# A change to a kernel

A Trainium2 kernel in raw Bass. Each change is traced through the code before it is run; then its result is given, and at the end why.

## The inputs

The reference program's inputs, by name, type and shape:

~~~text
L0_attn_hidden_states: float32 [1, 1024, 512]
L0_attn_up_w: float32 [128, 512]
L0_attn_gate_w: float32 [128, 512]
L0_attn_local_point: float32 [128]
L0_attn_local_approx_output: float32 [512, 128]
L0_attn_fuse_weight: float32 [512, 128, 6]
L0_attn_discount_factor: float32 [6]
L0_attn_ffn_gate_w: float32 [1248, 512]
L0_attn_ffn_up_w: float32 [1248, 512]
L0_attn_ffn_down_w: float32 [512, 1248]
L0_ffn_w1: float32 [1792, 512]
L0_ffn_w1_scale: float32 [14, 4]
L0_ffn_w3: float32 [1792, 512]
L0_ffn_w3_scale: float32 [14, 4]
L0_ffn_w2: float32 [512, 1792]
L0_ffn_w2_scale: float32 [4, 14]
L1_attn_Wq: float32 [512, 512]
L1_attn_bq: float32 [512]
L1_attn_Wk: float32 [512, 512]
L1_attn_bk: float32 [512]
L1_attn_Wv: float32 [512, 512]
L1_attn_bv: float32 [512]
L1_attn_Wo: float32 [512, 512]
L1_attn_bo: float32 [512]
L1_ffn_W: float32 [512, 512]
L1_ffn_b: float32 [512]
L1_ffn_Wq: float32 [256, 512]
L1_ffn_Wk: float32 [256, 512]
L1_ffn_A: float32 [8, 16, 512]
L1_ffn_Bm: float32 [8, 512, 16]
L2_ffn_weight: float32 [512, 512]
L2_ffn_bias: float32 [512]
L2_ffn_gate_w: float32 [8, 512]
L2_ffn_in_channel_scale: float32 [8, 512]
L2_ffn_out_channel_scale: float32 [8, 512]
L3_attn_Wq: float32 [4096, 512]
L3_attn_Wk: float32 [1024, 512]
L3_attn_Wv: float32 [1024, 512]
L3_attn_Wo: float32 [512, 4096]
L3_ffn_gate: float32 [8, 16]
L3_ffn_kernel: float32 [512, 512]
L3_ffn_bias: float32 [512]
L3_ffn_lora_A: float32 [16, 32, 512]
L3_ffn_lora_B: float32 [16, 512, 32]
L3_ffn_lora_A_shared: float32 [32, 512]
L3_ffn_lora_B_shared: float32 [512, 32]
~~~

## The kernel

This version passes the check below. Parts that the changes do not touch are left out, as marked.

~~~python
import numpy as np
import concourse.bass as bass
from concourse import mybir
F32 = mybir.dt.float32
F32R = mybir.dt.float32r
ALU = mybir.AluOpType
ACT = mybir.ActivationFunctionType
AX = mybir.AxisListType.X
P = 128
T = 1024
D = 512
TT = T // P
KT = D // P
HT = TT // 2
HALF = T // 2
CHUNK = 3 * D
PA = 2 * D
# ... lines 18 to 54 left out
        for half in halves:
# ... lines 56 to 84 left out
    for c, after in zip(calls, calls[1:] + [None]):
# ... lines 86 to 88 left out
class Chain:
    def __init__(self, eng, sem):
        self.eng, self.sem, self.value = eng, sem, 0
# ... lines 92 to 96 left out
    def link(self, ins):
        self.sig(ins)
        self.wait()
# ... lines 100 to 106 left out
def build(nc, inp, x_in, out, layers=ORDER):
# ... lines 108 to 110 left out
    def sem(name):
        if name not in sems:
            sems[name] = nc.alloc_semaphore(name)
        return sems[name]
# ... lines 115 to 188 left out
    spec = a("spec", [P, 4, HALF])
    sq = a("sq", [P, 4, HALF])
    power_hi = a("power_hi", [P, 2, HALF], F32R)
    power_lo = a("power_lo", [P, 2, HALF], F32R)
    power_sum = a("power_sum", [P, 2, HALF])
    nyq_hi = a("nyq_hi", [P, HALF], F32R)
    nyq_lo = a("nyq_lo", [P, HALF], F32R)
# ... lines 196 to 201 left out
    cross = a("cross", [P, 4, HALF])
    mix = a("mix", [P, 4, HALF])
    mix_hi = a("mix_hi", [P, 4, HALF], F32R)
    mix_lo = a("mix_lo", [P, 4, HALF], F32R)
# ... lines 206 to 269 left out
    Y = nc.alloc_psum_tensor("Y", [P, 4, D], F32)
    W = nc.alloc_psum_tensor("W", [P, 4, D], F32)
    def mm3(o, a_hi, a_lo, b_hi, b_lo, start, stop):
        nc.tensor.matmul(o, a_hi, b_hi, start=start, stop=False)
        nc.tensor.matmul(o, a_lo, b_hi, start=False, stop=False)
        return nc.tensor.matmul(o, a_hi, b_lo, start=False, stop=stop)
# ... lines 276 to 307 left out
        def sem(self, name):
            return sem(f"{self.m.tag}_{name}")
# ... lines 310 to 319 left out
        def row(self, u, q, lo=0, hi=None):
# ... lines 321 to 330 left out
    with nc.Block() as block:
# ... lines 332 to 394 left out
        def _(pool):
            nc.gpsimd.memset(minus_half[:, :], -0.5).then_inc(sem("pool_const"), 1)
            def split_lo(c, slot, sign=False, w_hi=w_hi, w_lo=w_lo, to=None):
                to = slot if to is None else to
                for part, lo, hi in (("a", 0, PA), ("b", PA, CHUNK)):
# ... lines 400 to 403 left out
                    else:
                        nc.gpsimd.tensor_tensor(w_lo[to][:, lo:hi], raw[:, slot, lo:hi], w_hi[to][:, lo:hi].bitcast(F32),
                                                ALU.subtract).then_inc(sem(f"w_lo_{part}"), 1)
# ... lines 407 to 438 left out
            def attention(c):
# ... lines 440 to 449 left out
                def phase(g, qt):
                    ph = Phase(c, g, qt)
                    def pad(u):
# ... lines 453 to 455 left out
                        for v, src in zip(m.v_pad[u % 2], (m.v_hi, m.v_lo)):
                            nc.gpsimd.tensor_tensor(v[:, :, old:old + HD1], m.zero[:, :, :], m.zero[:, :, :], ALU.add)
                            ins = nc.gpsimd.tensor_copy(v[:, 0:ph.nkb, new:new + HD1], src[:, 0:ph.nkb, new:new + HD1].bitcast(F32))
                        ins.then_inc(ph.sem("pad"), 1)
                    def normalise(u, q):
# ... lines 461 to 463 left out
                        nc.gpsimd.tensor_tensor(v, v, m.rinv[:, ph.sum_at(row)].broadcast_to((P, n)), ALU.mult)\
                            .then_inc(ph.sem("norm_pool"), 1)
                    def lo(i):
                        split_lo(ph.chunk + i, (c.cb + i) % 2, w_hi=m.w_hi, w_lo=m.w_lo, to=ph.w_slot(i))
                    if qt == 0:
                        lo(1)
                    if c.kind == ATT3:
                        for t in range(HT):
                            pool.wait_ge(ph.sem("by_sin"), ph.tiles + (t + 1))
                            rot = m.rot[t % 2][:, :, :].rearrange("p h d -> p (h d)")
                            nc.gpsimd.tensor_tensor(rot, rot, m.by_sin[:, :, :].rearrange("p h d -> p (h d)"), ALU.add)\
# ... lines 475 to 505 left out
        def _(act):
            n_scaled = [0]
            def split_hi(c, part, loop=None):
# ... lines 509 to 520 left out
                lo, hi = (0, PA) if part == "a" else (PA, CHUNK)
                nc.scalar.activation(w_hi[slot][:, lo:hi], raw[:, slot, lo:hi], ACT.Sign if sign else ACT.Copy)\
                    .then_inc(sem(f"w_hi_{part}"), 1)
            def turn(n, half):
                for t in range(HT):
                    act.wait_ge(sem("turned"), n * HT + t + 1)
                    nc.scalar.activation(xt_hi[:, :, tok(half, t):tok(half, t) + P],
                                         W[:, t % 2, :].rearrange("p (k q) -> p k q", k=KT), ACT.Copy).then_inc(sem("xt_hi"), 1)
            def gate0_terms(c, ms):
                for m in ms:
                    act.wait_ge(*((sem("term"), ORDERS * c.n + m) if m else (sem("up_copied"), c.n + 1)))
                    kw = {} if m == 0 else dict(scale=coef[:, m - 1:m])
                    nc.scalar.activation(term_hi[m][:, :], term[:, m, :], ACT.Copy if m == 0 else ACT.Identity, **kw)\
                        .then_inc(sem("term_hi"), 1)
            def gated_call(c):
                steps, cb, _ = gated(c)
                if c.kind == GATE0:
                    split_hi(cb, "a")
                    act.wait_ge(sem("w_free_a"), cb)
                    nc.scalar.activation(term[:, 0, :], W[:, 0, :], ACT.Copy).then_inc(sem("up_copied"), 1)
                    gate0_terms(c, [0])
                    split_hi(cb, "b")
                def step(i, j=None):
# ... lines 544 to 546 left out
                    act.wait_ge(sem("w_free_a"), off * 2 + (cb + i + 1))
                    nc.scalar.activation(s_buf[:, p, :], W[:, 2 * p, :], ACT.Silu).then_inc(sem("silu"), 1)
                    act.wait_ge(sem("h"), off * 2 + (c.sb + i + 1))
                    nc.scalar.activation(h_hi[p][:, :], h_buf[:, p, :], ACT.Copy).then_inc(sem("h_hi"), 1)
# ... lines 551 to 569 left out
            def ffn1_call(c):
                cb = c.cb
                split(cb + 1)
                split(cb + 2)
                act.wait_ge(sem("w_free_a"), cb + 2)
                nc.scalar.activation(q_sb[:, :, :], W[:, :, 0:EXP1 * DK1], ACT.Copy).then_inc(sem("q_copied"), 1)
                nc.scalar.activation(h1[:, :, :], Y[:, 0, :].rearrange("p (e r) -> p e r", r=RANK1), ACT.Copy)\
                    .then_inc(sem("h1_copied"), 1)
                split(cb + 3)
                act.wait_ge(sem("score1"), c.n + 1)
                nc.scalar.activation(soft1[:, :, :], score1[:, :, :], ACT.Exp, scale=DK1 ** -0.5).then_inc(sem("exp1"), 1)
                act.wait_ge(sem("wh_turned"), c.n + 1)
                nc.scalar.activation(wht_hi[:, :], W[:, 0, :], ACT.Copy).then_inc(sem("wht_hi"), 1)
                split(cb + 4)
            def ffn2_call(c):
                if c.first:
                    act.wait_ge(sem("aux"), c.aux)
                    nc.scalar.activation(small2_hi[:, :], small2[:, :], ACT.Copy)
                    nc.scalar.activation(chan_hi[0:E2, :], chan[0:E2, :], ACT.Copy).then_inc(sem("chan_hi"), 1)
                split(c.cb + 1)
                act.wait_ge(sem("logit"), c.n + 1)
                nc.scalar.activation(route[:, :, :], logit[:, :, :], ACT.Exp).then_inc(sem("exp2"), 1)
                act.wait_ge(sem("route_turned"), c.n + 1)
                nc.scalar.activation(rt_hi[0:E2, :], W[0:E2, 1, :], ACT.Copy).then_inc(sem("rt_hi"), 1)
                turn(c.ts[1], c.half)
                act.wait_ge(sem("out_scale"), c.n + 1)
                nc.scalar.activation(out_sc[:, :, :], W[:, :, :], ACT.Copy).then_inc(sem("out_sc"), 1)
                split(c.cb + 2)
            def att2_call(c):
                cb = c.cb
# ... lines 600 to 610 stand in the diff
                    nc.scalar.activation(corr[:, t, 0:D], W[:, t, :], ACT.Copy).then_inc(sem("corr"), 1)
                for t in range(HT):
                    act.wait_ge(sem("nmax2"), c.n * HT + t + 1)
# ... lines 614 to 621 stand in the diff
                    split(c.cb + 1)
                    act.wait_ge(sem("gmat"), c.n // 2 + 1)
                    nc.scalar.activation(gmat_hi[:, :], gmat[:, :, :].rearrange("p b r -> p (b r)"), ACT.Copy).then_inc(sem("gmat_hi"), 1)
                    split(c.cb + 2)
                    act.wait_ge(sem("eff"), c.n + 1)
                    nc.scalar.activation(aeff_hi[:, :, :], W[:, :, 0:B3 * R3], ACT.Copy).then_inc(sem("eff_hi"), 1)
                    split(c.cb + 3)
                    act.wait_ge(sem("eff"), c.n + 2)
                    nc.scalar.activation(beff_hi[:, :, :], Y[:, 0:2, :], ACT.Copy).then_inc(sem("eff_hi"), 1)
                split(c.mb + 1)
                act.wait_ge(sem("h3"), c.n + 1)
                nc.scalar.activation(h3_hi[:, :], h3[:, :], ACT.Copy)
                nc.scalar.activation(hs_hi[:, :], W[0:R3, 1, :], ACT.Copy).then_inc(sem("h3_hi"), 1)
                split(c.mb + 2)
            def attention(c):
                m = att[c.kind]
                def phase(g, qt):
                    ph = Phase(c, g, qt)
                    def hi(i):
                        slot = (c.cb + i) % 2
                        for part in "ab":
                            act.wait_ge(sem(f"raw{slot}"), g * (16 * m.ch // 2) + 16 * ((c.cb + i) // 2 + 1))
                            act.wait_ge(sem(f"w_free_{part}"), ph.chunk + (i + 1 - m.ch))
                            lo, hi_ = (0, PA) if part == "a" else (PA, CHUNK)
                            nc.scalar.activation(m.w_hi[ph.w_slot(i)][:, lo:hi_], raw[:, slot, lo:hi_], ACT.Copy)\
                                .then_inc(sem(f"w_hi_{part}"), 1)
                    def project1(t):
                        s, tt = t % 2, qt * HT + t
                        act.wait_ge(ph.sem("qkv"), ph.tiles + (t + 1))
                        for i, dst in ((0, m.q_parts[s][:, :, :, 0, :]), (1, m.k_parts[s][:, :, 0, :, :])):
                            src = m.qkv[:, s, i, :, :].rearrange("p h (one d) -> p h one d", one=1)
                            nc.scalar.activation(dst, src.broadcast_to((P, m.heads, 2, HD1)), ACT.Copy)
                        nc.scalar.activation(m.v_hi[:, tt, :], m.qkv[:, s, 2, :, :].rearrange("p h d -> p (h d)"), ACT.Copy)\
                            .then_inc(ph.sem("parts_hi"), 1)
                    def turned1(t):
                        act.wait_ge(ph.sem("qk_turned"), ph.tiles + (t + 1))
                        nc.scalar.activation(m.q[:, :, t * P:(t + 1) * P], Y[:, 0, :].rearrange("p (h q) -> p h q", q=P), ACT.Copy,
                                             scale=HD1 ** -0.5).then_inc(ph.sem("q_out"), 1)
                    def project3(t):
                        s, tt = t % 2, qt * HT + t
                        act.wait_ge(ph.sem("by_sin"), ph.tiles + (t + 1))
                        nc.scalar.activation(m.v_hi[:, tt, :], W[:, 2 * s + 1, P:2 * P], ACT.Copy).then_inc(ph.sem("v_hi"), 1)
                    def turned3(t):
                        tt = qt * HT + t
                        act.wait_ge(ph.sem("qk_turned"), ph.tiles + (t + 1))
                        nc.scalar.activation(m.q_hi[:, :, t * P:(t + 1) * P], Y[:, 0, :].rearrange("p (h q) -> p h q", q=P), ACT.Copy)
                        nc.scalar.activation(m.k_hi[:, tt * P:(tt + 1) * P], Y[:, 1, 0:P], ACT.Copy, scale=HD3 ** -0.5)\
# ... lines 669 to 677 left out
                    def upper(u, j):
# ... lines 679 to 681 left out
                        nc.scalar.activation(m.pt_hi[s][:, ph.cols(j):HALF], Y[:, s, ph.cols(j):HALF], ACT.Copy).then_inc(ph.sem("pt_hi"), 1)
                    def out(u):
# ... lines 684 to 686 left out
                        nc.scalar.activation(m.o_raw, Y[:, AV, :], ACT.Copy).then_inc(ph.sem("o_out"), 1)
                    def out_hi(u):
                        act.wait_ge(ph.sem("o_out"), ph.units + (u + 1))
                        nc.scalar.activation(m.o_hi[:, u, :], m.o_raw, ACT.Copy).then_inc(ph.sem("o_hi"), 1)
# ... lines 691 to 717 left out
                    else:
                        act.wait_ge(ph.sem("out"), ph.no + 1)
                        nc.scalar.activation(m.o_hi[:, 0, :], m.out[:, :], ACT.Copy).then_inc(ph.sem("o_hi"), 1)
# ... lines 721 to 732 left out
            nc.scalar.activation(ident_r[:, :], ident[:, :], ACT.Copy)
            nc.scalar.activation(mask_r[:, :], mask[:, :], ACT.Copy).then_inc(sem("const_r"), 1)
# ... lines 735 to 743 left out
        def _(dve):
            chain = Chain(dve, sem("dve"))
            xc = [0]
            def measure(half):
                for t in range(HT):
                    ins = nc.vector.bn_stats(stats[:, t, :], x[:, half * HT + t, :])
                chain.link(ins)
                for t in range(HT):
                    ins = nc.vector.bn_aggr(mv[:, t, :], stats[:, t, :])
                chain.link(ins)
                nc.vector.tensor_scalar(var_eps[:, :], mv[:, :, 1], EPS, None, ALU.add).then_inc(sem("var_ready"), 1)
            def turn_in(ln, half):
                dve.wait_ge(sem("rstd"), ln + 1)
                for t in range(HT):
                    nc.vector.tensor_scalar(xn[:, t, :], x[:, half * HT + t, :], mv[:, t, 0:1], rstd[:, t:t + 1],
                                            ALU.subtract, ALU.mult).then_inc(sem("turn_in"), 1)
            def turn(n, half):
                for t in range(HT):
                    dve.wait_ge(sem("xt_hi"), n * HT + t + 1)
                    sl = slice(tok(half, t), tok(half, t) + P)
                    nc.vector.tensor_tensor(xt_lo[:, :, sl], W[:, t % 2, :].rearrange("p (k q) -> p k q", k=KT),
                                            xt_hi[:, :, sl].bitcast(F32), ALU.subtract).then_inc(sem("xt_lo"), 1)
# ... lines 766 to 774 left out
            def scale(n, j=None, of=0):
# ... lines 776 to 780 left out
                nc.vector.tensor_tensor(v, v, sc.broadcast_to((P, 3 * KT, P)), ALU.mult).then_inc(sem("scaled"), 1)
            def residual(half, coef_, name, count):
                dve.wait_ge(sem(name), count)
                for t in range(HT):
                    nc.vector.scalar_tensor_tensor(x[:, half * HT + t, :], Y[:, t, :], coef_, x[:, half * HT + t, :],
                                                   ALU.mult, ALU.add).then_inc(sem("x_ready"), 1)
                    xc[0] += 1
            def term_lo_of(c, ms):
                for m in ms:
                    dve.wait_ge(sem("term_hi"), (ORDERS + 1) * c.n + m + 1)
                    if m == 0:
                        ins = nc.vector.tensor_tensor(term_lo[0][:, :], term[:, 0, :], term_hi[0][:, :].bitcast(F32), ALU.subtract)
                    else:
                        ins = nc.vector.scalar_tensor_tensor(term_lo[m][:, :], term[:, m, :], coef[:, m - 1:m],
                                                             term_hi[m][:, :].bitcast(F32), ALU.mult, ALU.subtract)
                    ins.then_inc(sem("term_lo"), 1)
            def gated_call(c):
                steps, cb, after = gated(c)
                def step(i, j=None):
# ... lines 800 to 802 left out
                    nc.vector.tensor_tensor(h_buf[:, p, :], W[:, 2 * p + 1, :], s_buf[:, p, :], ALU.mult).then_inc(sem("h"), 1)
                    dve.wait_ge(sem("h_hi"), off * 2 + (c.sb + i + 1))
                    nc.vector.tensor_tensor(h_lo[p][:, :], h_buf[:, p, :], h_hi[p][:, :].bitcast(F32), ALU.subtract)\
                        .then_inc(sem("h_lo"), 1)
                def power(m):
                    ins = nc.vector.tensor_tensor(term[:, m, :], term[:, m - 1, :], delta[:, :], ALU.mult)
                    if m == 5:
                        chain.link(ins)
                        ins = nc.vector.tensor_tensor(term[:, m, :], term[:, m, :], near[:, :], ALU.mult)
                    ins.then_inc(sem("term"), 1)
                    dve.wait_ge(sem("term"), ORDERS * c.n + m)
                if c.kind == GATE0:
# ... lines 815 to 817 left out
                    dve.wait_ge(sem("w_free_a"), cb)
                    chain.link(nc.vector.tensor_scalar(delta[:, :], W[:, 1, :], lpoint[:, 0:1], None, ALU.subtract))
                    dve.wait_ge(sem("up_copied"), c.n + 1)
                    chain.link(nc.vector.tensor_scalar(near[:, :], delta[:, :], -THD, None, ALU.is_ge))
                    nc.vector.scalar_tensor_tensor(near[:, :], delta[:, :], THD, near[:, :], ALU.is_le, ALU.mult)\
# ... lines 823 to 826 left out
                    for m in (1, 2):
                        power(m)
                    term_lo_of(c, (1, 2))
                    step(1)
                    for m in (3, 4, 5, 6):
                        power(m)
# ... lines 833 to 851 left out
                residual(c.half, 0.5 if c.kind == FFN0 else 1.0, "w_free_b", cb + steps + after)
            def add_bias(c, bias):
# ... lines 854 to 857 left out
                chain.link(nc.vector.scalar_tensor_tensor(xs, b, 0.5, xs, ALU.mult, ALU.add))
            def over(ap, n):
                return ap.rearrange("p (m one) -> p m one", one=1).broadcast_to((ap.shape[0], ap.shape[1], n))
            def ffn1_call(c):
                add_bias(c, bias1)
                dve.wait_ge(sem("q_copied"), c.n + 1)
                chain.link(nc.vector.tensor_tensor(prod[:, :, :].rearrange("p (t e) d -> p t (e d)", t=HT), W[:, :, EXP1 * DK1:D],
                                                   q_sb[:, :, :], ALU.mult))
                s2 = score1[:, :, :].rearrange("p t e -> p (t e)")
                chain.link(nc.vector.tensor_reduce(s2, prod[:, :, :], AX, ALU.add))
                chain.link(nc.vector.tensor_reduce(top1[:, :], score1[:, :, :], AX, ALU.max))
                nc.vector.tensor_tensor(score1[:, :, :], score1[:, :, :], over(top1[:, :], EXP1), ALU.subtract).then_inc(sem("score1"), 1)
                dve.wait_ge(sem("exp1"), c.n + 1)
                chain.link(nc.vector.tensor_reduce(top1[:, :], soft1[:, :, :], AX, ALU.add))
                chain.link(nc.vector.reciprocal(top1[:, :], top1[:, :]))
                chain.link(nc.vector.tensor_tensor(soft1[:, :, :], soft1[:, :, :], over(top1[:, :], EXP1), ALU.mult))
                dve.wait_ge(sem("h1_copied"), c.n + 1)
                nc.vector.tensor_tensor(wh[:, :, :], h1[:, :, :], over(soft1[:, :, :].rearrange("p t e -> p (t e)"), RANK1), ALU.mult)\
                    .then_inc(sem("wh"), 1)
                dve.wait_ge(sem("wht_hi"), c.n + 1)
                nc.vector.tensor_tensor(wht_lo[:, :], W[:, 0, :], wht_hi[:, :].bitcast(F32), ALU.subtract).then_inc(sem("wht_lo"), 1)
                prepare(c)
                residual(c.half, 0.5, "w_free_a", c.cb + 4)
            def ffn2_call(c):
                add_bias(c, bias2)
                if c.first:
                    dve.wait_ge(sem("chan_hi"), c.n // 2 + 1)
                    nc.vector.tensor_tensor(small2_lo[:, :], small2[:, :], small2_hi[:, :].bitcast(F32), ALU.subtract)
                    nc.vector.tensor_tensor(chan_lo[0:E2, :], chan[0:E2, :], chan_hi[0:E2, :].bitcast(F32), ALU.subtract)\
                        .then_inc(sem("chan_lo"), 1)
                dve.wait_ge(sem("logits"), c.n + 1)
                lg = W[:, 0, 0:HT * E2].rearrange("p (t e) -> p t e", e=E2)
                chain.link(nc.vector.tensor_reduce(top2[:, :], lg, AX, ALU.max))
                nc.vector.tensor_tensor(logit[:, :, :], lg, over(top2[:, :], E2), ALU.subtract).then_inc(sem("logit"), 1)
                dve.wait_ge(sem("exp2"), c.n + 1)
                chain.link(nc.vector.tensor_reduce(top2[:, :], route[:, :, :], AX, ALU.add))
                chain.link(nc.vector.reciprocal(top2[:, :], top2[:, :]))
                nc.vector.tensor_tensor(route[:, :, :], route[:, :, :], over(top2[:, :], E2), ALU.mult).then_inc(sem("route"), 1)
                dve.wait_ge(sem("rt_hi"), c.n + 1)
                nc.vector.tensor_tensor(rt_lo[0:E2, :], W[0:E2, 1, :], rt_hi[0:E2, :].bitcast(F32), ALU.subtract).then_inc(sem("rt_lo"), 1)
                for t in range(HT):
                    dve.wait_ge(sem("in_scale"), c.n * HT + t + 1)
                    nc.vector.tensor_tensor(xn[:, t, :], W[:, t, :], xn[:, t, :], ALU.mult).then_inc(sem("turn_in"), 1)
                turn(c.ts[1], c.half)
                prepare(c)
                dve.wait_ge(sem("out_sc"), c.n + 1)
                dve.wait_ge(sem("w_free_a"), c.cb + 2)
                for t in range(HT):
                    ins = nc.vector.tensor_tensor(scaled_y[:, t, :], Y[:, t, :], out_sc[:, t, :], ALU.mult)
                chain.link(ins)
                for t in range(HT):
                    xs = x[:, c.half * HT + t, :]
                    nc.vector.scalar_tensor_tensor(xs, scaled_y[:, t, :], 0.5, xs, ALU.mult, ALU.add).then_inc(sem("x_ready"), 1)
                    xc[0] += 1
# ... lines 912 to 924 stand in the diff
                    nc.vector.tensor_scalar(nmax2[:, t:t + 1], top8[:, t, 0:1], -1.0, None, ALU.mult).then_inc(sem("nmax2"), 1)
                    chain.link(nc.vector.memset(top8[:, t, TOPK:8], NONE))
                    chain.sig(nc.vector.match_replace(marked[:, t, 0:D + 2], top8[:, t, :], corr[:, t, 0:D + 2], BIG))
                chain.wait()
                for t in range(HT):
                    dve.wait_ge(sem("ex2"), c.n * HT + t + 1)
                    ins = nc.vector.scalar_tensor_tensor(ex2[:, t, :], marked[:, t, 0:D], BIG, ex2[:, t, :], ALU.is_equal, ALU.mult,
                                                         accum_out=sum2[:, t:t + 1])
                    chain.sig(ins)
                chain.wait()
                chain.link(nc.vector.reciprocal(sum2[:, :], sum2[:, :]))
                for t in range(HT):
# ... lines 937 to 951 stand in the diff
                add_bias(c, bias3)
                if c.first:
                    g = over(gate_rep[:, :], R3)
                    r = same_rank[:, :].rearrange("p (one r) -> p one r", one=1).broadcast_to((P, 4 * B3, R3))
                    nc.vector.tensor_tensor(gmat[:, :, :], g, r, ALU.mult).then_inc(sem("gmat"), 1)
                    dve.wait_ge(sem("gmat_hi"), c.n // 2 + 1)
                    nc.vector.tensor_tensor(gmat_lo[:, :], gmat[:, :, :].rearrange("p b r -> p (b r)"), gmat_hi[:, :].bitcast(F32),
                                            ALU.subtract).then_inc(sem("gmat_lo"), 1)
                    dve.wait_ge(sem("eff_hi"), c.n + 1)
                    nc.vector.tensor_tensor(aeff_lo[:, :, :], W[:, :, 0:B3 * R3], aeff_hi[:, :, :].bitcast(F32), ALU.subtract)\
                        .then_inc(sem("eff_lo"), 1)
                    dve.wait_ge(sem("eff_hi"), c.n + 2)
                    nc.vector.tensor_tensor(beff_lo[:, :, :], Y[:, 0:2, :], beff_hi[:, :, :].bitcast(F32), ALU.subtract)\
                        .then_inc(sem("eff_lo"), 1)
                dve.wait_ge(sem("down3"), c.n + 1)
                nc.vector.tensor_tensor(h3[:, :], W[:, 0, :], own_block[:, :], ALU.mult).then_inc(sem("h3"), 1)
                dve.wait_ge(sem("h3_hi"), c.n + 1)
                nc.vector.tensor_tensor(h3_lo[:, :], h3[:, :], h3_hi[:, :].bitcast(F32), ALU.subtract)
                nc.vector.tensor_tensor(hs_lo[:, :], W[0:R3, 1, :], hs_hi[:, :].bitcast(F32), ALU.subtract).then_inc(sem("h3_lo"), 1)
                prepare(c)
                residual(c.half, 0.5, "w_free_b", c.mb + 2)
            def attention(c):
                m = att[c.kind]
                if c.kind == ATT1:
                    dve.wait_ge(sem("aux"), c.aux)
                    b = m.bias_o[:, :].rearrange("p (one d) -> p one d", one=1).broadcast_to((P, TT, D))
                    dve.wait_ge(sem("turn_in"), (c.ts[1] + 1) * HT)
                    chain.link(nc.vector.tensor_tensor(x[:, :, :], x[:, :, :], b, ALU.add))
                else:
                    dve.wait_ge(sem("aux"), c.aux)
                def phase(g, qt):
# ... lines 983 to 985 left out
                    def project1(t):
# ... lines 987 to 991 left out
                        nc.vector.tensor_tensor(qkv, W[:, 2 * s, 0:n], b, ALU.add).then_inc(ph.sem("qkv"), 1)
                        dve.wait_ge(ph.sem("parts_hi"), ph.tiles + (t + 1))
                        for i, hi, dst in ((0, m.q_parts[s][:, :, :, 0, :], m.q_parts[s][:, :, :, 1, :]),
                                           (1, m.k_parts[s][:, :, 0, :, :], m.k_parts[s][:, :, 1, :, :])):
                            src = m.qkv[:, s, i, :, :].rearrange("p h (one d) -> p h one d", one=1)
                            nc.vector.tensor_tensor(dst, src.broadcast_to((P, m.heads, 2, HD1)), hi.bitcast(F32), ALU.subtract)
                        nc.vector.tensor_tensor(m.v_lo[:, tt, :], m.qkv[:, s, 2, :, :].rearrange("p h d -> p (h d)"),
                                                m.v_hi[:, tt, :].bitcast(F32), ALU.subtract).then_inc(ph.sem("v_lo"), 1)
                    def turned1(t):
                        tt = qt * HT + t
                        dve.wait_ge(ph.sem("qk_turned"), ph.tiles + (t + 1))
                        nc.vector.tensor_copy(m.k[:, :, tt * P:(tt + 1) * P], Y[:, 1, :].rearrange("p (h q) -> p h q", q=P))\
                            .then_inc(ph.sem("k_out"), 1)
                    def project3(t):
# ... lines 1006 to 1015 left out
                        nc.vector.tensor_tensor(m.rot[s][:, :, :].rearrange("p h (two d) -> p (h two) d", two=2), qk.rearrange("p (h d) -> p h d", d=HD3 // 2),
                                                cos.broadcast_to((P, 2 * H, HD3 // 2)), ALU.mult)
                        nc.vector.scalar_tensor_tensor(out2[:, :, 0, :], pair[:, :, 1, :], -1.0, sin, ALU.mult, ALU.mult)
                        nc.vector.tensor_tensor(out2[:, :, 1, :], pair[:, :, 0, :], sin, ALU.mult).then_inc(ph.sem("by_sin"), 1)
                        dve.wait_ge(ph.sem("v_hi"), ph.tiles + (t + 1))
                        nc.vector.tensor_tensor(m.v_lo[:, tt, :], W[:, 2 * s + 1, P:2 * P], m.v_hi[:, tt, :].bitcast(F32), ALU.subtract)\
                            .then_inc(ph.sem("v_lo"), 1)
                    def turned3(t):
# ... lines 1024 to 1026 left out
                        nc.vector.tensor_tensor(m.q_lo[:, :, q], Y[:, 0, :].rearrange("p (h q) -> p h q", q=P),
                                                m.q_hi[:, :, q].bitcast(F32), ALU.subtract)
                        nc.vector.scalar_tensor_tensor(m.k_lo[:, kk], Y[:, 1, 0:P], HD3 ** -0.5, m.k_hi[:, kk].bitcast(F32),
                                                       ALU.mult, ALU.subtract).then_inc(ph.sem("k_out"), 1)
# ... lines 1031 to 1035 left out
                    def inverse(row):
# ... lines 1037 to 1039 left out
                        if qt == 0 or row < HT:
                            dve.wait_ge(ph.sem("rinv"), ph.rows + (row + 1))
                            v = ph.row(row // HT, row % HT)
                            nc.vector.tensor_scalar(v, v, inv, None, ALU.mult).then_inc(ph.sem("norm_dve"), 1)
                    def lower(u, j):
# ... lines 1045 to 1048 left out
                        nc.vector.tensor_tensor(m.pt_lo[s][:, q], Y[:, s, q], m.pt_hi[s][:, q].bitcast(F32), ALU.subtract)\
                            .then_inc(ph.sem("pt_lo"), 1)
                    def out_lo(u):
# ... lines 1052 to 1054 left out
                        nc.vector.tensor_tensor(m.o_lo[:, i, :], src, m.o_hi[:, i, :].bitcast(F32), ALU.subtract)\
# ... lines 1056 to 1086 left out
                    if c.kind == ATT1:
                        dve.wait_ge(ph.sem("av"), ph.units + m.heads)
                        nc.vector.tensor_tensor(m.out[:, :], Y[:, AV, :], m.out[:, :], ALU.mult).then_inc(ph.sem("out"), 1)
                        dve.wait_ge(ph.sem("out"), ph.no + 1)
                    out_lo(m.heads - 1)
                    for t in range(HT):
                        dve.wait_ge(ph.sem("wo"), ph.no * HT + (t + 1))
                        xs = x[:, qt * HT + t, :]
                        nc.vector.tensor_tensor(xs, Y[:, 2 + t % 2, :], xs, ALU.add).then_inc(sem("x_ready"), 1)
# ... lines 1096 to 1122 left out
        def _(pe):
# ... lines 1124 to 1132 left out
            def xt(half, k, lo=0, hi=HALF):
                return (xt_hi[:, k, half * HALF + lo:half * HALF + hi], xt_lo[:, k, half * HALF + lo:half * HALF + hi])
# ... lines 1135 to 1137 left out
            def gated_call(c):
                steps, cb, after = gated(c)
                def up(i, j=None):
# ... lines 1141 to 1147 left out
                    for g in range(2):
                        for k in range(KT):
                            w = slice((g * KT + k) * P, (g * KT + k + 1) * P)
                            ins = mm3(W[:, 2 * p + g, :], w_hi[s][:, w], w_lo[s][:, w], *xt(c.half, k), k == 0, k == KT - 1)
                    ins.then_inc(sem("w_free_a"), 1)
                def down(i, j=None):
# ... lines 1154 to 1157 left out
                    last = i == steps - 1 and not after and j is None
                    for t in range(HT):
                        q = slice(t * P, (t + 1) * P)
                        ins = mm3(Y[:, t, :], h_hi[p][:, q], h_lo[p][:, q], w_hi[s][:, PA:CHUNK], w_lo[s][:, PA:CHUNK],
                                  i == 0 and c.kind == FFN0, last)
                    ins.then_inc(sem("w_free_b"), 1)
                def terms(chunk, lo, m, start, stop, signal):
                    s = chunk % 2
                    pe.wait_ge(sem("term_lo"), (ORDERS + 1) * c.n + m + 1)
                    for t in range(HT):
                        q = slice(t * P, (t + 1) * P)
                        ins = mm3(Y[:, t, :], term_hi[m][:, q], term_lo[m][:, q], w_hi[s][:, lo:lo + D], w_lo[s][:, lo:lo + D],
# ... lines 1170 to 1172 left out
                if c.kind == GATE0:
                    s = (cb - 1) % 2
                    pe.wait_ge(sem("w_lo_a"), cb)
                    for g in range(2):
                        for k in range(KT):
                            w = slice((g * KT + k) * P, (g * KT + k + 1) * P)
                            ins = mm3(W[:, g, :], w_hi[s][:, w], w_lo[s][:, w], *xt(c.half, k), k == 0, k == KT - 1)
                    ins.then_inc(sem("w_free_a"), 1)
                up(0)
                y_free(c)
                if c.kind == GATE0:
                    pe.wait_ge(sem("w_lo_b"), cb)
                    terms(cb - 1, PA, 0, True, False, "w_free_b")
# ... lines 1186 to 1192 left out
                if c.kind == GATE0:
                    for q in range(2):
# ... lines 1195 to 1197 left out
                        terms(chunk, D, 3 * q + 2, False, False, "w_free_a")
                        pe.wait_ge(sem("w_lo_b"), chunk + 1)
                        terms(chunk, PA, 3 * q + 3, False, q == 1, "w_free_b")
            def parts(chunk, lo, hi, rows=P):
                s = chunk % 2
                return w_hi[s][0:rows, lo:hi], w_lo[s][0:rows, lo:hi]
# ... lines 1204 to 1207 left out
            def ffn1_call(c):
                cb = c.cb
                for chunk, part, ks in ((cb, "a", (0, 1)), (cb, "b", (2,)), (cb + 1, "a", (3,))):
                    ready(chunk, part)
                    for t in range(HT):
                        for k in ks:
                            lo = PA if part == "b" else (k % 3) * D
                            ins = mm3(W[:, t, :], *xt(c.half, k, *blk(t)), *parts(chunk, lo, lo + D), k == 0, k == 3)
# ... lines 1216 to 1218 left out
                for t in range(HT):
                    for k in range(KT):
                        ins = mm3(Y[:, 0, t * P:(t + 1) * P], *xt(c.half, k, *blk(t)), *parts(cb + 1, D + k * P, D + (k + 1) * P),
                                  k == 0, k == KT - 1)
                ins.then_inc(sem("w_free_a"), 1)
                for chunk, part, ks in ((cb + 1, "b", (0,)), (cb + 2, "a", (1, 2)), (cb + 2, "b", (3,))):
                    ready(chunk, part)
                    for t in (1, 2, 3, 0):
                        if chunk == cb + 1 and t == 0:
                            pe.wait_ge(sem("h1_copied"), c.n + 1)
                        for k in ks:
                            lo = PA if part == "b" else (k - 1) * D
                            ins = mm3(Y[:, t, :], *xt(c.half, k, *blk(t)), *parts(chunk, lo, lo + D), k == 0, False)
# ... lines 1232 to 1239 left out
                for t in range(HT):
                    lo, hi = blk(t)
                    ins = mm3(Y[:, t, :], wht_hi[:, lo:hi], wht_lo[:, lo:hi], *parts(cb + 3, 0, D), False, True)
                ins.then_inc(sem("w_free_a"), 1)
                pe.wait_ge(sem("w_free_b"), cb + 3)
                pe.sem_inc(sem("w_free_b"), 1)
            def ffn2_call(c):
                pe.wait_ge(sem("chan_lo"), c.n // 2 + 1)
                for t in range(HT):
                    for k in range(KT):
                        w = slice(k * E2, (k + 1) * E2)
                        ins = mm3(W[:, 0, t * E2:(t + 1) * E2], *xt(c.half, k, *blk(t)), small2_hi[:, w], small2_lo[:, w],
                                  k == 0, k == KT - 1)
                ins.then_inc(sem("logits"), 1)
                pe.wait_ge(sem("route"), c.n + 1)
                for t in range(HT):
                    ins = nc.tensor.transpose(W[0:E2, 1, t * P:(t + 1) * P], route[:, t, :], ident[:, :])
                ins.then_inc(sem("route_turned"), 1)
                pe.wait_ge(sem("rt_lo"), c.n + 1)
                for t in range(HT):
                    lo, hi = blk(t)
                    mm3(W[:, t, :], rt_hi[0:E2, lo:hi], rt_lo[0:E2, lo:hi], chan_hi[0:E2, 0:D], chan_lo[0:E2, 0:D], True, True)\
                        .then_inc(sem("in_scale"), 1)
                turn(c.ts[1])
                for t in range(HT):
                    lo, hi = blk(t)
                    ins = mm3(W[:, t, :], rt_hi[0:E2, lo:hi], rt_lo[0:E2, lo:hi], chan_hi[0:E2, D:], chan_lo[0:E2, D:], True, True)
                ins.then_inc(sem("out_scale"), 1)
                y_free(c)
                for chunk, part, ks in ((c.cb, "a", (0, 1)), (c.cb, "b", (2,)), (c.cb + 1, "a", (3,))):
                    ready(chunk, part)
                    for t in range(HT):
                        for k in ks:
                            lo = PA if part == "b" else (k % 3) * D
                            x_hi, x_lo = xt(c.half, k, *blk(t))
                            w = w_hi[chunk % 2][:, lo:lo + D]
                            nc.tensor.matmul(Y[:, t, :], x_hi, w, start=k == 0, stop=False)
                            ins = nc.tensor.matmul(Y[:, t, :], x_lo, w, start=False, stop=k == 3)
                    ins.then_inc(sem(f"w_free_{part}"), 1)
                pe.wait_ge(sem("w_free_b"), c.cb + 1)
                pe.sem_inc(sem("w_free_b"), 1)
                pe.wait_ge(sem("out_sc"), c.n + 1)
            def att2_call(c):
                cb = c.cb
                def transform(pieces, last):
                    for k, (chunk, part, lo, signal) in enumerate(pieces):
                        ready(chunk, part)
                        for f in range(4):
                            ins = mm3(Y[:, f, :], *parts(chunk, lo + f * P, lo + (f + 1) * P), *xt(c.half, k), k == 0, k == 3)
                        if signal:
                            ins.then_inc(sem(signal), 1)
# ... lines 1291 to 1299 stand in the diff
                    ins.then_inc(sem(f"w_free_{part}"), 1)
                ready(cb + 2, "a")
                for t in range(HT):
                    q = slice(*blk(t))
                    ins = mm3(W[:, t, :], nyq_hi[0:1, q], nyq_lo[0:1, q], *parts(cb + 2, 0, D, 1), False, True)
                ins.then_inc(sem("correlated"), 1)
                turn(c.ts[1])
                transform([(cb + 2, "a", D, "w_free_a"), (cb + 2, "b", PA, "w_free_b"), (cb + 3, "a", 0, None),
# ... lines 1308 to 1316 stand in the diff
                    if signal:
                        ins.then_inc(sem(f"w_free_{part}"), 1)
            def ffn3_call(c):
                if c.first:
                    cb = c.cb
                    where = lambda k: ((cb, "a", 0), (cb, "a", D), (cb, "b", PA), (cb + 1, "a", 0), (cb + 1, "a", D), (cb + 1, "b", PA),
                                       (cb + 2, "a", 0), (cb + 2, "a", D))[k]
                    pe.wait_ge(sem("gmat_lo"), c.n // 2 + 1)
                    G = B3 * R3
                    for k in range(4):
                        chunk, part, lo = where(k)
                        ready(chunk, part)
                        for j in range(KT):
                            ins = mm3(W[:, j, 0:G], *parts(chunk, lo + j * P, lo + (j + 1) * P), gmat_hi[:, k * G:(k + 1) * G],
                                      gmat_lo[:, k * G:(k + 1) * G], k == 0, k == 3)
                        if k in (1, 2):
                            ins.then_inc(sem(f"w_free_{part}"), 1)
                    ins.then_inc(sem("eff"), 1)
                    y_free(c)
                    for k in range(4):
                        chunk, part, lo = where(4 + k)
                        ready(chunk, part)
                        for g in range(2):
                            q = slice(k * G + g * P, k * G + (g + 1) * P)
                            ins = mm3(Y[:, g, :], gmat_hi[:, q], gmat_lo[:, q], *parts(chunk, lo, lo + D), k == 0, k == 3)
                        if k < 2:
                            ins.then_inc(sem(f"w_free_{part}"), 1)
                    ins.then_inc(sem("eff"), 1)
                    pe.wait_ge(sem("eff"), c.n + 2)
                    pe.sem_inc(sem("w_free_a"), 1)
                    pe.sem_inc(sem("w_free_b"), 1)
# ... lines 1348 to 1351 left out
                for k in range(KT):
                    mm3(W[:, 0, :], aeff_hi[:, k, hb], aeff_lo[:, k, hb], *xt(c.half, k), k == 0, k == 3)
                for k in range(KT):
                    lo = D + k * R3
                    ins = mm3(W[0:R3, 1, :], *parts(mb + 1, lo, lo + R3), *xt(c.half, k), k == 0, k == 3)
                ins.then_inc(sem("down3"), 1)
                y_free(c)
                for chunk, part, ks in ((mb, "a", (0, 1)), (mb, "b", (2,)), (mb + 1, "a", (3,))):
                    ready(chunk, part)
                    for t in range(HT):
                        for k in ks:
                            lo = PA if part == "b" else (k % 3) * D
                            ins = mm3(Y[:, t, :], *xt(c.half, k, *blk(t)), *parts(chunk, lo, lo + D), k == 0, False)
# ... lines 1365 to 1367 left out
                for t in range(HT):
                    q = slice(*blk(t))
                    mm3(Y[:, t, :], h3_hi[:, q], h3_lo[:, q], beff_hi[:, c.half, :], beff_lo[:, c.half, :], False, False)
                    ins = mm3(Y[:, t, :], hs_hi[:, q], hs_lo[:, q], *parts(mb + 1, PA, CHUNK, R3), False, True)
                ins.then_inc(sem("w_free_b"), 1)
            def attention(c):
                m = att[c.kind]
                def phase(g, qt):
# ... lines 1376 to 1385 left out
                    def project(t):
# ... lines 1387 to 1390 left out
                        for k in range(KT):
                            if c.kind == ATT1:
                                w = part_(0, k * 384, (k + 1) * 384)
                                ins = mm3(W[:, 2 * s, 0:384], *xt(half, k, *q), *w, k == 0, k == KT - 1)
                            else:
                                lo = (k % 2) * 768
                                w = part_(k // 2, lo, lo + D)
                                mm3(W[:, 2 * s, :], *xt(half, k, *q), *w, k == 0, k == KT - 1)
                                w = part_(k // 2, lo + D, lo + 768)
                                ins = mm3(W[:, 2 * s + 1, 0:256], *xt(half, k, *q), *w, k == 0, k == KT - 1)
                        ins.then_inc(ph.sem("proj"), 1)
                    def turned(t):
                        if t:
                            pe.wait_ge(ph.sem("k_out"), ph.tiles + t)
                        if c.kind == ATT1:
# ... lines 1406 to 1408 left out
                            for b, src in ((0, m.q_parts[t % 2]), (1, m.k_parts[t % 2])):
                                v = src[:, :, :, :, :].rearrange("p h a b d -> p (h a b d)").bitcast(F32)
                                for i in range(4):
                                    ins = nc.tensor.transpose(Y[:, b, i * P:(i + 1) * P], v[:, i * P:(i + 1) * P], ident[:, :])
                        else:
                            pe.wait_ge(ph.sem("rot"), ph.tiles + (t + 1))
                            for h in range(m.heads + 1):
                                ins = nc.tensor.transpose(Y[:, h // 4, (h % 4) * P:(h % 4 + 1) * P], m.rot[t % 2][:, h, :], ident[:, :])
                        ins.then_inc(ph.sem("qk_turned"), 1)
                    def scores(u, q):
# ... lines 1419 to 1422 left out
                        for b in range(i // 4 + 1):
# ... lines 1424 to 1429 left out
                            else:
                                qq = slice(q * P, (q + 1) * P)
                                mm3(out_, m.q_hi[:, u, qq], m.q_lo[:, u, qq], m.k_hi[:, lo:hi], m.k_lo[:, lo:hi], True, not diag)
                        nc.tensor.matmul(W[:, 2 * s + b, i * P - lo:hi - lo], ident_r[:, :], mask_r[:, :], start=False, stop=True)\
                            .then_inc(ph.sem("scores"), 1)
                    def turn_p(u, j):
# ... lines 1436 to 1444 left out
                        for q in range(ph.cols(j) // P, HT):
                            ins = nc.tensor.transpose(Y[:, b % PT_SLOTS, q * P:(q + 1) * P], ph.row(u, q, j * P, (j + 1) * P), ident[:, :])
                        ins.then_inc(ph.sem("p_turned"), 1)
                    def values(u, j):
# ... lines 1449 to 1461 left out
                        ins = mm3(Y[:, AV, lo:HALF], v_hi[:, j, :], v_lo[:, j, :], m.pt_hi[s][:, lo:HALF], m.pt_lo[s][:, lo:HALF], start, stop)
# ... lines 1463 to 1511 left out
                    for t in range(HT):
# ... lines 1513 to 1515 left out
                        for h in range(n):
                            w = part_(first + h // 3, (h % 3) * D, (h % 3 + 1) * D)
                            ins = mm3(Y[:, 2 + t % 2, :], m.o_hi[:, h, t * P:(t + 1) * P], m.o_lo[:, h, t * P:(t + 1) * P], *w, h == 0, h == n - 1)
# ... lines 1519 to 1634 left out
~~~

## The check

Each version is built for the chip and then run in the instruction-level simulator with its race detector on. The run must end, and the outputs must be finite and agree with the reference within bounds. A version can fail by a data race, a semaphore race, a deadlock, NaN or inf, wrong values, a read of memory that it has not written, or a refusal by the build. The simulator fills memory that was never written with NaN and refuses most reads of bytes that still belong to an earlier tile. The race detector takes semaphore waits and drains, with what follows from them, as order. Queue order serves between TensorE's matmuls and transposes, except in the row-tile case below; on another engine it does not order a compute instruction's write after an earlier compute instruction's read, whatever the distance. It also counts as data races, when nothing orders them, two engines on one PSUM bank and 32-partition quadrant, reads included; two matmuls from different row tiles of one tiling mode into one bank and quadrant; and two Pool instructions in which different Q7 cores both read or both write the same 16 partitions, the cores being counted from each operand's start partition. A wait on an engine's compute instruction covers its earlier compute instructions. Most reads of SBUF or PSUM bytes last written under another tensor's name are refused, padding included.

## Change 1, to the kernel above

~~~diff
--- before.py
+++ after.py
@@ -600,11 +600,13 @@
                 split(cb + 1)
                 split(cb + 2)
                 act.wait_ge(sem("spectrum"), 2 * c.n + 1)
+                for f in range(2):
+                    nc.scalar.activation(sq[:, f:4:2, :], Y[:, f:4:2, :], ACT.Square).then_inc(sem("sq"), 1)
+                nc.scalar.activation(nyq_hi[0:1, :], sq[0:1, 2, :], ACT.Copy)
+                for f in range(2):
+                    act.wait_ge(sem("power"), 2 * c.n + f + 1)
+                    nc.scalar.activation(power_hi[:, f, :], power_sum[:, f, :], ACT.Copy).then_inc(sem("power_hi"), 1)
                 nc.scalar.activation(spec[:, :, :], Y[:, :, :], ACT.Copy).then_inc(sem("spec"), 1)
-                nc.scalar.activation(sq[:, :, :], Y[:, :, :], ACT.Square).then_inc(sem("sq"), 1)
-                act.wait_ge(sem("power"), c.n + 1)
-                nc.scalar.activation(power_hi[:, :, :], power_sum[:, :, :], ACT.Copy)
-                nc.scalar.activation(nyq_hi[0:1, :], sq[0:1, 2, :], ACT.Copy).then_inc(sem("power_hi"), 1)
                 split(cb + 3)
                 act.wait_ge(sem("correlated"), c.n + 1)
                 for t in range(HT):
@@ -614,8 +616,9 @@
                     nc.scalar.activation(ex2[:, t, :], W[:, t, :], ACT.Exp, bias=nmax2[:, t:t + 1]).then_inc(sem("ex2"), 1)
                 turn(c.ts[1], c.half)
                 split(cb + 4)
-                act.wait_ge(sem("mix"), c.n + 1)
-                nc.scalar.activation(mix_hi[:, :, :], mix[:, :, :], ACT.Copy).then_inc(sem("mix_hi"), 1)
+                for f in range(4):
+                    act.wait_ge(sem("mix"), 4 * c.n + f + 1)
+                    nc.scalar.activation(mix_hi[:, f, :], mix[:, f, :], ACT.Copy).then_inc(sem("mix_hi"), 1)
                 split(cb + 5)
             def ffn3_call(c):
                 if c.first:
@@ -912,13 +915,19 @@
             def att2_call(c):
                 dve.wait_ge(sem("turn_in"), (c.ts[0] + 1) * HT)
                 nc.vector.memset(corr[:, :, D:D + 2], NONE)
-                dve.wait_ge(sem("sq"), c.n + 1)
-                chain.link(nc.vector.tensor_tensor(power_sum[:, :, :], sq[:, 0:2, :], sq[:, 2:4, :], ALU.add))
-                nc.vector.tensor_copy(power_sum[0:1, 0, :], sq[0:1, 0, :]).then_inc(sem("power"), 1)
-                dve.wait_ge(sem("power_hi"), c.n + 1)
-                dve.wait_ge(sem("power"), c.n + 1)
-                nc.vector.tensor_tensor(power_lo[:, :, :], power_sum[:, :, :], power_hi[:, :, :].bitcast(F32), ALU.subtract)
-                nc.vector.tensor_tensor(nyq_lo[0:1, :], sq[0:1, 2, :], nyq_hi[0:1, :].bitcast(F32), ALU.subtract).then_inc(sem("power_lo"), 1)
+                for f in range(2):
+                    dve.wait_ge(sem("sq"), 2 * c.n + f + 1)
+                    ins = nc.vector.tensor_tensor(power_sum[:, f, :], sq[:, f, :], sq[:, f + 2, :], ALU.add)
+                    if f == 0:
+                        chain.link(ins)
+                        ins = nc.vector.tensor_copy(power_sum[0:1, 0, :], sq[0:1, 0, :])
+                    ins.then_inc(sem("power"), 1)
+                for f in range(2):
+                    dve.wait_ge(sem("power_hi"), 2 * c.n + f + 1)
+                    if f == 0:
+                        nc.vector.tensor_tensor(nyq_lo[0:1, :], sq[0:1, 2, :], nyq_hi[0:1, :].bitcast(F32), ALU.subtract)
+                    nc.vector.tensor_tensor(power_lo[:, f, :], power_sum[:, f, :], power_hi[:, f, :].bitcast(F32), ALU.subtract)\
+                        .then_inc(sem("power_lo"), 1)
                 for t in range(HT):
                     dve.wait_ge(sem("corr"), c.n * HT + t + 1)
                     chain.link(nc.vector.max(top8[:, t, :], corr[:, t, 0:D]))
@@ -937,15 +946,25 @@
                     nc.vector.tensor_scalar(xn[:, t, :], ex2[:, t, :], sum2[:, t:t + 1], None, ALU.mult).then_inc(sem("turn_in"), 1)
                 turn(c.ts[1], c.half)
                 dve.wait_ge(sem("spectrum"), 2 * c.n + 2)
-                nc.vector.tensor_tensor(sq[:, :, :], Y[:, :, :], spec[:, :, :], ALU.mult)
-                nc.vector.tensor_tensor(cross[:, 0:2, :], Y[:, 0:2, :], spec[:, 2:4, :], ALU.mult)
-                chain.link(nc.vector.tensor_tensor(cross[:, 2:4, :], Y[:, 2:4, :], spec[:, 0:2, :], ALU.mult))
-                nc.vector.tensor_tensor(mix[:, 0:2, :], sq[:, 0:2, :], sq[:, 2:4, :], ALU.add)
-                chain.link(nc.vector.tensor_tensor(mix[:, 2:4, :], cross[:, 2:4, :], cross[:, 0:2, :], ALU.subtract))
-                nc.vector.tensor_copy(mix[0:1, 0, :], sq[0:1, 0, :])
-                nc.vector.tensor_copy(mix[0:1, 2, :], sq[0:1, 2, :]).then_inc(sem("mix"), 1)
-                dve.wait_ge(sem("mix_hi"), c.n + 1)
-                nc.vector.tensor_tensor(mix_lo[:, :, :], mix[:, :, :], mix_hi[:, :, :].bitcast(F32), ALU.subtract).then_inc(sem("mix_lo"), 1)
+                def mix_lo_of(f):
+                    dve.wait_ge(sem("mix_hi"), 4 * c.n + f + 1)
+                    nc.vector.tensor_tensor(mix_lo[:, f, :], mix[:, f, :], mix_hi[:, f, :].bitcast(F32), ALU.subtract)\
+                        .then_inc(sem("mix_lo"), 1)
+                for f in range(4):
+                    if f < 2:
+                        chain.link(nc.vector.tensor_tensor(sq[:, f:4:2, :], Y[:, f:4:2, :], spec[:, f:4:2, :], ALU.mult))
+                        ins = nc.vector.tensor_tensor(mix[:, f, :], sq[:, f, :], sq[:, f + 2, :], ALU.add)
+                    else:
+                        nc.vector.tensor_tensor(cross[:, f - 2, :], Y[:, f - 2, :], spec[:, f, :], ALU.mult)
+                        chain.link(nc.vector.tensor_tensor(cross[:, f, :], Y[:, f, :], spec[:, f - 2, :], ALU.mult))
+                        ins = nc.vector.tensor_tensor(mix[:, f, :], cross[:, f, :], cross[:, f - 2, :], ALU.subtract)
+                    if f in (0, 2):
+                        chain.link(ins)
+                        ins = nc.vector.tensor_copy(mix[0:1, f, :], sq[0:1, f, :])
+                    ins.then_inc(sem("mix"), 1)
+                    if f:
+                        mix_lo_of(f - 1)
+                mix_lo_of(3)
                 prepare(c)
                 residual(c.half, 1.0, "w_free_b", c.cb + 5)
             def ffn3_call(c):
@@ -1291,9 +1310,9 @@
                     return ins
                 y_free(c)
                 transform([(cb, "a", 0, None), (cb, "a", D, "w_free_a"), (cb, "b", PA, "w_free_b"), (cb + 1, "a", 0, "spectrum")], None)
-                pe.wait_ge(sem("power_lo"), c.n + 1)
                 for part, lo, f in (("a", D, 0), ("b", PA, 1)):
                     ready(cb + 1, part)
+                    pe.wait_ge(sem("power_lo"), 2 * c.n + f + 1)
                     for t in range(HT):
                         q = slice(*blk(t))
                         ins = mm3(W[:, t, :], power_hi[:, f, q], power_lo[:, f, q], *parts(cb + 1, lo, lo + D), f == 0, False)
@@ -1308,9 +1327,10 @@
                            (cb + 3, "a", D, "w_free_a")], None)
                 pe.wait_ge(sem("w_free_a"), cb + 4)
                 pe.sem_inc(sem("spectrum"), 1)
-                pe.wait_ge(sem("mix_lo"), c.n + 1)
+                pe.wait_ge(sem("mix"), 4 * c.n + 4)
                 for f, (chunk, part, lo, signal) in enumerate([(cb + 3, "b", PA, 1), (cb + 4, "a", 0, 0), (cb + 4, "a", D, 1), (cb + 4, "b", PA, 1)]):
                     ready(chunk, part)
+                    pe.wait_ge(sem("mix_lo"), 4 * c.n + f + 1)
                     for t in range(HT):
                         q = slice(*blk(t))
                         ins = mm3(Y[:, t, :], mix_hi[:, f, q], mix_lo[:, f, q], *parts(chunk, lo, lo + D), f == 0, f == 3)
~~~

### Trace

1. The hunks, in order.
   - ACT, spectrum part: `sq` is now squared in two pieces, planes (0,2) and (1,3) of `Y`. `nyq_hi` is copied directly after. `power_hi` goes plane by plane, and `spec` moves behind it. Semaphores `sq`, `power` and `power_hi` now count 2 per call.
   - ACT, mix part: four `mix_hi` copies; `mix` and `mix_hi` count 4 per call.
   - DVE, power part: `power_sum` and `power_lo` per plane; `nyq_lo` goes before `power_lo` plane 0.
   - DVE, mix part: `sq`, `cross`, `mix` and `mix_lo` per plane, with `mix_lo_of` one plane behind.
   - PE, correlation: waits `power_lo` at 2n+f+1 inside the loop.
   - PE, inverse: waits `mix` at 4n+4, then `mix_lo` at 4n+f+1 per plane.

2. ACT squares, call n=0. The wait `spectrum` >= 1 passes once PE has finished four planes of `Y`. Trip f=0 uses `f:4:2` = planes 0 and 2 and raises `sq` to 1. Trip f=1 uses planes 1 and 3 and raises it to 2. For n=1 the values are 3 and 4, and DVE waits for 2*1+0+1 = 3 and 4. Shapes are [P,2,HALF] on both sides. The operand spans PSUM banks, and the Trainium skill's advanced details allow several banks to be read by one instruction. All in bounds.

3. The next ACT instruction is `nc.scalar.activation(nyq_hi[0:1, :], sq[0:1, 2, :], ACT.Copy)`. Who wrote plane 2 of `sq`? `nc.scalar.activation(sq[:, f:4:2, :], Y[:, f:4:2, :], ACT.Square)` at f=0, on ACT, two instructions earlier. Is there a wait between them? The instructions run Square(0,2), Square(1,3), Copy to `nyq_hi`. The first ACT wait afterwards is `act.wait_ge(sem("power"), 2 * c.n + f + 1)`, which stands after the copy. ACT never waits on `sq`, and the last wait before the copy is `spectrum`, which precedes both squares.

4. Did the removed code have the order? There `act.wait_ge(sem("power"), c.n + 1)` stood between the Square and the `nyq_hi` copy. `power` was raised by DVE only after its wait on `sq`, so the write was proved complete. The change moves the copy in front of that wait, so the proof is lost.

5. Can ACT queue order close it? The check takes waits and drains as order and grants queue order only to TensorE. The Trainium skill's Vector engine page reports a same-engine read-after-write read stale, a ScalarE accumulator output used as the next op's `scale` included, and a semaphore removes it. It also says that one intervening DVE op removes the staleness. Here one ACT op intervenes, but that measurement is not a stated guarantee for ScalarE, and the check names no such distance as order. The printed code treats the same pattern as needing a wait: `out_hi` waits on `o_out`, raised by ACT's own copy into `m.o_raw`, and `gate0_terms` waits on `up_copied`, raised by ACT itself. The write of `sq[0,2,:]` and its read stay unordered. This is a read-after-write race on every call.

6. `power_hi`. DVE f=0: waits `sq` 1, adds planes 0 and 2, chain link, patches row 0, `power` 1. DVE f=1: waits `sq` 2, adds planes 1 and 3, `power` 2. ACT waits 1 then 2, each before reading its plane. This order holds.

7. `nyq_lo` and `power_lo`. DVE waits `power_hi` 1, raised by an ACT instruction later than the `nyq_hi` copy, so `nyq_hi` is covered. Its own `power_sum` is covered too, because ACT waited on `power` first. For f=1, `power_hi` 2 implies `power` 2. `nyq_lo` reads `sq` plane 2 with `sq` 1 already met. PE f=0 needs `power_lo` 1 and f=1 needs 2; the later `nyq_lo` matmul follows both waits. Closed.

8. `spec` is now copied after `power_hi`. May PE overwrite `Y` first? The correlation writes `W`. The second `transform` into `Y` follows `turn(c.ts[1])`, whose input DVE makes after `ex2`, which ACT raises after `spec` in its order; a wait on an ACT instruction covers its earlier ones. DVE's first read of `spec` is also behind its `corr` and `ex2` waits. No DVE access of `Y` falls beside the ACT read, as DVE works on `sq` and `power_sum` then. Closed.

9. Reuse of `sq` by DVE in the mix part. `chain.link(... sq[:, f:4:2, :] ...)` overwrites planes that `nyq_lo`, the adds and ACT's `nyq_hi` copy read. PE waited on `power_lo` before `correlated`, ACT waited on that before `corr`, and DVE waited on `corr`. All earlier reads are ordered.

10. Mix loop on DVE, n=0.
    - f=0: `sq` planes 0,2 linked; `mix` plane 0; link; row patch; `mix` 1.
    - f=1: planes 1,3 linked; `mix` 2; then `mix_lo_of(0)` waits `mix_hi` 1.
    - f=2: `cross[0]`, then `cross[2]` linked, and that wait covers both; subtraction linked; patch from `sq[0:1,2]`, linked since f=0; `mix` 3; `mix_lo_of(1)`.
    - f=3: `cross[1]`, `cross[3]`, `mix` 4, `mix_lo_of(2)`, then `mix_lo_of(3)` waits `mix_hi` 4.

    Each `mix_lo_of(f)` reads `mix[:, f, :]`, complete because ACT waited for `mix` f+1.

11. Is there a cycle? ACT waits `mix` f+1, which DVE raises before it asks for `mix_hi` f+1. PE waits for `mix` 4, and ACT's four copies depend only on DVE at that stage. ACT's `split(cb + 4)` reuses the slot of chunk cb+2, whose parts the second transform frees before the mix work. `split(cb + 5)` comes after `mix_hi`, and PE frees chunk cb+3 part b at f=0 with chunk cb+3 already split. No deadlock appears.

12. Banks in the inverse part. PE starts with f=0 writing all four `Y` banks. `mix` 4 is raised after `cross[:, 3, :]` was linked, the last DVE read of `Y`. `pe.wait_ge(sem("mix"), 4 * c.n + 4)` closes the PSUM collision; without it `mix_lo` 1 alone would have left DVE reads of `Y` open.

13. Semaphores: `sq`, `power_hi` and `mix_hi` are raised by ACT only; `power`, `power_lo`, `mix` and `mix_lo` by DVE only. Each wait is met by one engine's ordered increments. Totals of 2 and 4 per call match the multipliers.

14. Weighing. Counts, banks, shapes and cross-engine order hold. One fault remains: ACT's copy into `nyq_hi` reads `sq[0:1, 2, :]`, written by ACT two instructions before with no wait between. It is present on every schedule and met in the first `att2_call`. The forecast is a data race on `sq`; the remaining doubt is whether an intervening ScalarE instruction would count as order.

Verdict before the run: it fails with a data race (chance of passing: 10 in 100).

### Result

The version failed with a data race.

~~~text
RaceCondition: Single-core race (core 0)
READ(a2_sq_118) without proper synchronization with prior op WRITE(a2_sq_118) which is Activation instruction #1266, but this READ is only synchronized with Activation instructions through #1262.
Prior Instruction I-3062 : ACT Activation wait:S[spectrum]>=1 out=[dt.float32@a2_sq_118_set:[[2048, 128], [1024, 2], [1, 512]]] in=[dt.float32@Y_set:[[2048, 128], [1024, 2], [1, 512]], 0, 1, 0] func=ActivationFunctionType.Square  update:S[sq]++1
Current Instruction I-3064 : ACT Activation out=[dt.float32r@a2_nyq_hi_122_set:[[512, 1], [1, 512]]] in=[dt.float32@a2_sq_118_set+1024:[[2048, 1], [1, 512]], 0, 1, 0] func=ActivationFunctionType.Copy 
~~~

## Trying a fix

Steps 3 to 5 found this. I-3062 is the f=0 Square (ACT #1266) writing planes 0 and 2 of `sq`; I-3064 is the `nyq_hi` copy reading plane 2 (+1024), ordered only through #1262. It needs a wait for `sq` 2n+1.

~~~diff
--- before.py
+++ after.py
@@ -603,4 +603,5 @@
                 for f in range(2):
                     nc.scalar.activation(sq[:, f:4:2, :], Y[:, f:4:2, :], ACT.Square).then_inc(sem("sq"), 1)
+                act.wait_ge(sem("sq"), 2 * c.n + 1)
                 nc.scalar.activation(nyq_hi[0:1, :], sq[0:1, 2, :], ACT.Copy)
                 for f in range(2):
~~~

The f=0 Square raises `sq` to 2n+1 after writing plane 2, so the added wait orders that write before the copy. It cannot deadlock: both Squares already stand ahead of it in ACT's queue and need nothing later. The increment to 2n+2 follows the counted one on ACT, as for DVE's wait. The copy still precedes `power_hi`, so `nyq_lo` stays covered. A fault hidden in the mix loop, which this run never reached, is the remaining risk. Chance of passing: 87 in 100.

The patched version passed the check.

The pass confirms that this wait closes the reported race and that the check meets no later fault, in the mix loop included; the patched version was not run on a chip. The patch cures the fault. The wait asks for the f=0 `Square` alone; the second `Square` stands ahead of it in ACT's queue and is not waited for. Placing the copy after the first `power` wait, ahead of the `power_hi` copy, would also supply the order.

## Why change 1 failed

The deciding rule comes from the check: it takes waits and drains as order and grants queue order only to TensorE, so an ACT read of bytes that ACT itself wrote must be ordered after the write by a wait or a drain, or by what follows from them. Before the change, ACT's wait on `power` gave that order, since DVE raised `power` only after waiting on `sq`.

On a chip, harm is unclear. The Trainium skill's Vector engine page measures stale same-engine reads, but one intervening DVE op removed them. Here one ScalarE instruction intervenes, and no measurement shown covers a ScalarE tensor input. Not run.

The trace in hindsight. Steps 3 to 5 decided it and hold. The first result settles step 14's doubt: an intervening ACT instruction does not count as order for the checker.

That run by itself said nothing of steps 6 to 13. The patched version's pass agrees with their outcome: no second race, no deadlock and no wrong value was met. Step 8 leaned on `turn` and step 11 on `split`, whose bodies are partly left out, so the pass supports what the printed lines alone could not show.

To carry over. When a read on ScalarE, VectorE or Pool of bytes that the same engine wrote is moved ahead of a wait, check whether that wait was what proved the write complete. For the checker, an intervening instruction is no substitute.
